# Bidirectional gated recurrence layer followed by a selective-scan layer

A Trainium2 kernel in raw Bass, and a series of changes to it. Each change is traced through the code, then its result is given.

The kernel runs two sequence layers over a 192-channel, 3136-step input held in `x1`; the lines printed most fully are those of the second, a selective scan taken forward over seven chunks of 448 steps and then backward. Each engine runs its own queue: a loop over 336 state pairs issues decay, product, scan, output and sum work, and `side(g)` inserts the planned steps of the normalization, convolution, step size, gate and output projection. Planned tensor jobs take PSUM banks 6 and 7 in turn, and the early ones also banks 0 to 3, which later hold the decays. `c_wt` counts finished jobs and `c_wf[b]` counts the frees of bank b, so a job waits until the earlier user of its bank has been read. Other semaphores order the scan stages, and the sync queue moves rows between DRAM and SBUF.

## The inputs

The reference program's inputs, by name, type and shape:

~~~text
x: float32 [16, 192, 56, 56]
L0_conv_Wk: float32 [192, 192]
L0_conv_Wv: float32 [192, 192]
L0_conv_Wr: float32 [192, 192]
L0_conv_Wo: float32 [192, 192]
L0_conv_ln_g: float32 [192]
L0_conv_ln_b: float32 [192]
L0_conv_w_decay: float32 [192]
L0_conv_u: float32 [192]
L1_conv_g1: float32 [192]
L1_conv_b1: float32 [192]
L1_conv_g2: float32 [192]
L1_conv_b2: float32 [192]
L1_conv_W_in_x: float32 [384, 192]
L1_conv_W_in_z: float32 [384, 192]
L1_conv_conv_w_f: float32 [384, 4]
L1_conv_conv_b_f: float32 [384]
L1_conv_W_xproj_f: float32 [44, 384]
L1_conv_W_dt_f: float32 [384, 12]
L1_conv_dt_bias_f: float32 [384]
L1_conv_A_log_f: float32 [384, 16]
L1_conv_D_f: float32 [384]
L1_conv_conv_w_b: float32 [384, 4]
L1_conv_conv_b_b: float32 [384]
L1_conv_W_xproj_b: float32 [44, 384]
L1_conv_W_dt_b: float32 [384, 12]
L1_conv_dt_bias_b: float32 [384]
L1_conv_A_log_b: float32 [384, 16]
L1_conv_D_b: float32 [384]
L1_conv_W_out: float32 [192, 384]
L1_conv_b_out: float32 [192]
~~~

## The kernel

This version passes the check below. Parts that the changes do not touch are left out, as marked.

~~~python
from contextlib import ExitStack
import concourse.bass as bass
from concourse import mybir
F32 = mybir.dt.float32
ALU = mybir.AluOpType
ACT = mybir.ActivationFunctionType
B, C, L = 16, 192, 3136
CP, CJ = 96, 2
T, NC = 448, 7
EJ = 3
NS = 16
R = 12
CLAMP = 30.0
NI = 2 * NC
NP = NS // 2
PER = EJ * NP
Q = NI * PER
CHUNK = [(0, c) for c in range(NC)] + [(1, c) for c in reversed(range(NC))]
T1 = T + 1
W2 = 2 * T + 1
ON_VECTOR = [[0, 1, 0, 1, 1, 0, 1, 0]] * 3
NV = [0]
for _q in range(Q):
    NV.append(NV[-1] + ON_VECTOR[_q // NP % EJ][_q % NP])
AHEAD, LAG = 2, 2
NB, NH, NPR = 3, 3, 3
NXC, NDT, NDU = 5, 6, 4
DECAY, DUBANK, YBANK, WBANK = (0, 2), 4, 5, (6, 7)
class Waits:
    def __init__(self, e):
        self.e, self.at = e, {}
    def wait_ge(self, sem, value):
        if value > self.at.get(sem.num, 0):
            self.e.wait_ge(sem, value)
            self.at[sem.num] = value
def ch(c):
    return slice(c * T, (c + 1) * T)
def rev(ap, s):
    return ap[:, ::-1] if s else ap
def side_schedule():
    pe, act, dve, pool, sp = [], [], [], [], []
    def conv(i, e, t):
        pe.append((t, "cv", i, e))
        act.extend([(t + 1.9, "c1", i, e), (t + 2.6, "c2", i, e), (t + 3.2, "c3", i, e), (t + 3.9, "c4", i, e)])
        dve.append((t + 4.6, "xc", i, e))
    def step_size(i, e, t):
        pe.append((t, "t", i, e))
        act.extend([(t + 1, "t1", i, e), (t + 2, "t2", i, e), (t + 2.6, "t3", i, e)])
        dve.append((t + (2.9 if CHUNK[i][0] else 3.4), "td", i, e))
        pool.append((t + 4.2, "du", i, e))
        act.append((max(NP * (EJ * i + e) - 2, t + 4.5), "dp", i, e))
    def project(i, t, u, v):
        pe.append((t, "xp", i, 0))
        act.append((t + v, "p1", i, 0))
        sp.append((t + 1.5, "cw", i, 0))
        for e in range(EJ):
            step_size(i, e, t + u[e])
        for G in range(4):
            r = PER * i - NP + 2 * G
            sp.append((max(r + 1, t + 2), "bl", i, G))
            sp.append((max(r + 3, t + 2.1), "cl", i, G))
    def gate(i, e, t):
        pe.append((t, "z", i, e))
        act.extend([(t + 2, "z1", i, e), (t + 2.7, "z2", i, e), (t + 3.3, "z3", i, e), (t + 4, "z4", i, e)])
        pool.append((t + 4.8, "g", i, e))
    for i in range(NI):
        s = CHUNK[i][0]
        t = PER * (i - 1) if i else -60
        if not s:
            act += [(t - 1.7, "ns", i, 0)]
            pe += [(t - 0.2, "n1", i, 0), (t - 0.2, "n1", i, 1), (t + 2.1, "n2", i, 0)]
            act += [(t + 1.5, "nq", i, 0), (t + 1.5, "nq", i, 1), (t + 3.0, "nr", i, 0), (t + 4.6, "xh", i, 0)]
            pool += [(t + 3.4, "nm", i, 0)]
            sp += [(t + 5, "nw", i, 0), (t + 8, "xw", i, 0)]
            for e, (u, v) in enumerate(((4.2, 6.4), (4.3, 7.4), (6.2, 11))):
                pe.append((t + u, "x", i, e))
                act.append((t + u + 1.2, "xe", i, e))
                conv(i, e, t + v)
            project(i, t + 15.6, (1.2, 1.7, 4.7), 1.2)
        else:
            sp += [(t, "xl", i, 0), (t + 15, "nl", i, 0)]
            for e, v in enumerate((1.3, 8.7, 10.7)):
                conv(i, e, t + v)
            project(i, t + 15.6, (1.9, 2.3, 5), 1.5)
            gate(i, 0, t + 21.6)
            gate(i, 1, t + 24)
            gate(i, 2, t + 31)
            for k in range(CJ):
                o = t + 2 * PER + (4, 6)[k]
                pe.append((o, "o", i, k))
                act.append((o + 2.4, "ou", i, k))
            sp.append((o + 3.4, "out", i, 0))
            sp.append((t + PER + 4, "yl", i, 0))
        for e in range(EJ):
            t = NP * (EJ * i + e + 1) + LAG - 1
            if not s:
                act.append((t + 0.9, "ye", i, e))
            else:
                dve.append((t + 1.5, "ye", i, e))
        if not s:
            sp.append((t + 1.5, "ys", i, 0))
    sp += [(PER * (NC - 1) + 6, "dg", 1, 0), (PER * (NI - 1) + 2, "dg", 0, 0)]
    dve += [(PER * (i + 2) + 12 if i < NI - 2 else Q + 5, "st", CHUNK[i][1], 0) for i in range(NC, NI - 1)]
    plans = [sorted(p, key=lambda a: a[0]) for p in (pe, act, dve, pool, sp)]
    jobs, used = {}, {}
    for k, (t, name, i, e) in enumerate(plans[0]):
        banks = WBANK if t >= -10 else [*WBANK, 0, 1, 2, 3]
        b = banks[k % len(banks)]
        jobs[name, i, e] = (k, b, used.get(b, 0))
        used[b] = used.get(b, 0) + 1
        if t < -10:
            first = dict(used)
    return plans, jobs, first
class Steps:
    def __init__(self, plan):
        self.plan, self.next = plan, 0
    def due(self, g):
        while self.next < len(self.plan) and self.plan[self.next][0] < g + 1:
            self.next += 1
            yield self.plan[self.next - 1][1:]
# ... lines 121 to 123 left out
def build(nc, d, ctx):
    def sb(name, shape, dt=F32):
        return ctx.enter_context(nc.sbuf_tensor(name, shape, dt))
    def sem(name):
        return ctx.enter_context(nc.semaphore(name))
    ident = sb("ident", [128, 128])
    grp = sb("grp", [CP, CP])
    ones = sb("ones", [128, 128])
    w0 = sb("w0", [CP, CJ, 3 * C])
    wo = [sb(f"wo{k}", [128, C]) for k in range(2)]
    lnv = sb("lnv", [128, 2, 2])
    wuv = sb("wuv", [128, 2, 4])
    outb = sb("outb", [CP, CJ])
    bout = sb("bout", [CP, CJ])
    half = sb("half", [128, 1])
    cent = sb("cent", [CP, CJ, C])
    wx = sb("wx", [CP, CJ, 384])
    wz = sb("wz", [CP, CJ, 384])
    vec1 = sb("vec1", [CP, 4, CJ])
    wout = sb("wout", [128, EJ, C])
    bxz = sb("bxz", [128, 3, EJ])
    xpw = [sb(f"xpw{s}", [128, EJ, 64]) for s in range(2)]
    wdt = [sb(f"wdt{s}", [R, 384]) for s in range(2)]
    Am = [sb(f"A{s}", [128, EJ, NS]) for s in range(2)]
    diag = sb("diag", [128, EJ, 4, 128])
# ... lines 149 to 159 left out
    ps = ctx.enter_context(nc.psum_tensor("ps", [128, 8, 512], F32))
    s_ld = [sem(f"x_loaded{c}") for c in range(NC)]
    cd = nc.dram_tensor("bc_rows", (2, 2 * NS, T), F32, kind="Internal").ap()
    nd = nc.dram_tensor("x_normed", (NC, CP, CJ, T), F32, kind="Internal").ap()
    xd = nc.dram_tensor("x_projected", (NC + 1, 128, EJ, T), F32, kind="Internal").ap()
    dd = nc.dram_tensor("taps", (2, 128, EJ, 4, 128), F32, kind="Internal").ap()
    yd = nc.dram_tensor("y_forward", (NC, 128, EJ, T), F32, kind="Internal").ap()
    def x_of(x, b):
        return x[bass.ds(b, 1)].rearrange("o (j p) n -> p (o j) n", p=CP)
    loads = [
        (ident, d["c_ident"]), (grp, d["c_grp"]), (ones, d["c_ones"]),
        (cent, d["c_cent"]),
        (w0[:, :, 0:C], d["wk"]), (w0[:, :, C:2 * C], d["wv"]), (w0[:, :, 2 * C:3 * C], d["wr"]),
        (wo[0], d["wo0"]), (wo[1], d["wo1"]), (lnv, d["lnv"]), (wuv[:, :, 0:2], d["wuv"]), (bout, d["b_out"]),
        (wx, d["wx"]), (wz, d["wz"]), (vec1, d["vec1"]), (wout, d["wout"]),
    ]
    for s in range(2):
        loads += [(xpw[s], d[f"xpw{s}"]), (wdt[s], d[f"wdt{s}"]), (Am[s], d[f"alog{s}"]),
                  (vece[s][:, 0:3, :], d[f"vece{s}"]), (tap[:, s, :], d[f"tap{s}"])]
    s_w = sem("weights_loaded")
    s_we = sem("weights_exp")
# ... lines 181 to 184 left out
    with nc.Block() as blk:
        @blk.sync
        def _(e):
            for dst, src in loads:
                e.dma_start(dst[:], src).then_inc(s_w, 16)
            for c in range(NC):
                e.dma_start(x1[:, :, ch(c)], x_of(d["x"], 0)[:, :, ch(c)]).then_inc(s_ld[c], 16)
            e.wait_ge(s_wz, 1)
            e.dma_start(xd[NC][:, :, 0:3], zero[:, :, :]).then_inc(s_wd, 16)
# ... lines 194 to 206 left out
        def _(e):
# ... lines 208 to 210 left out
            e.wait_ge(s_wv, 1)
            e.tensor_tensor(wuv[:, :, 3], wuv[:, :, 2], wuv[:, :, 1], ALU.add).then_inc(s_wv, 1)
            e.wait_ge(s_wv, 2)
            e.tensor_scalar(wuv[:, :, 3], wuv[:, :, 3], 40.0, None, ALU.min, ALU.bypass).then_inc(s_wv, 1)
# ... lines 215 to 262 left out
        def vector(self, e, w, base):
            w.wait_ge(self.t, 1)
            e.tensor_tensor(gs[:, 0, :], mv[:, :, 0], self.pm, ALU.subtract).then_inc(self.v, 1)
            w.wait_ge(self.v, base + 1)
            e.tensor_tensor(gs[:, 1, :], gs[:, 0, :], gs[:, 0, :], ALU.mult).then_inc(self.v, 1)
            w.wait_ge(self.v, base + 2)
            e.tensor_tensor(gs[:, 2, :], mv[:, :, 1], gs[:, 1, :], ALU.add).then_inc(self.v, 1)
            w.wait_ge(self.t, 2)
            e.tensor_scalar(gs[:, 3, :], self.pv, 1e-5, None, ALU.add, ALU.bypass).then_inc(self.v, 1)
            w.wait_ge(self.a, 2)
            e.scalar_tensor_tensor(gs[:, 5, :], self.pm, -1.0, gs[:, 4, :], ALU.mult, ALU.mult).then_inc(self.v, 1)
            return base + 5
# ... lines 275 to 300 left out
    NU = 3 * NC
    MID = NC // 2
    CLOSE = [(MID, MID)] + [(s, c) for s in range(MID + 1, NC) for c in (s, NC - 1 - s)]
    GATES = [(0, MID), (2, MID)]
# ... lines 305 to 335 left out
    KB, VB, JB = 4, 5, (6, 7)
# ... lines 337 to 339 left out
    def seg(ap):
        return ap.rearrange("p (a b) -> p a b", a=2)[:, :, 1:T1]
    def both(ap):
        return ap.rearrange("p (a b) -> p a b", a=2)
# ... lines 344 to 347 left out
    def nth(n, k):
        return 2 + (n - 1) // 2 * 4 + 2 * k + (n - 1) % 2 if n else k
    BANKS = {MID: (JB, JB), MID + 1: (JB, (2, 3)), MID + 2: ((KB, VB), (2, 3)), MID + 3: ((0, 1), JB)}
    def bank(n, k):
        return ps[:, BANKS[CLOSE[n][0]][k][n % 2], 0:T]
    HPOOL = [(MID, 0), (MID, 2), (MID + 1, 0), (MID + 1, 1), (MID + 1, 2), (MID + 2, 0), (MID + 2, 1), (MID + 2, 2),
             (MID + 3, 2)]
    HDVE = [(MID + 3, 0), (MID + 3, 1)]
# ... lines 356 to 391 left out
    ROUNDS = 3 * NC + 12
# ... lines 393 to 412 left out
        def side(g):
            for name, n, k in steps.due(g):
                if name == "h":
                    i = HDVE.index((n, k))
                    a, b, m, units = both_ways(n, k)
                    w.wait_ge(b_y, units)
                    w.wait_ge(b_rg, m + 1)
                    e.tensor_tensor(a, a, b, ALU.add).then_inc(b_hx, 1)
                    w.wait_ge(b_hx, i + 1)
                    e.tensor_tensor(a, a, sg[:, m, :], ALU.mult).then_inc(b_hv, 1)
                    continue
                s, c = CLOSE[n]
                late_rows, f = late(n)
                o = bank(n, 0)
                ha, hm = ys[:, 3 * c, :], ys[late_rows, 3 * s + 2, :]
                if name == "hc":
                    w.wait_ge(b_mn, n + 1)
                    e.tensor_tensor(ha, ha, o, ALU.subtract).then_inc(b_hc, 1)
                    e.tensor_tensor(hm, hm, rev(o[late_rows, :], f), ALU.subtract).then_inc(b_hc, 1)
                if name == "hn":
                    w.wait_ge(b_rs, n + 1)
                    e.tensor_tensor(ha, ha, o, ALU.mult).then_inc(b_hn, 1)
                    e.tensor_tensor(hm, hm, rev(o[late_rows, :], f), ALU.mult).then_inc(b_hn, 1)
                if name == "xo":
                    x = x1[:, k, ch(c)]
                    w.wait_ge(b_op, nth(n, k) + 1)
                    e.scalar_tensor_tensor(x, bank(n, k)[0:CP, :], outb[:, k:k + 1], x, ALU.add, ALU.add).then_inc(b_xo, 1)
                    w.wait_ge(b_xo, nth(n, k) + 1)
                    e.bn_stats(st[:, k, c, :], x).then_inc(b_ag, 1)
# ... lines 442 to 486 left out
        def product(b, m, s, t):
            f, r = x1[:, :, ch(s)], x1[:, :, ch(NC - 1 - s)]
            o = C * m
            for i in range(CJ):
                last = dict(start=i == 0, stop=i == 1)
                if t == 0:
                    k = e.matmul(ps[:, b, 0:T], ws[:, i, o:o + 128], f[:, i, :], **last)
                if t == 1:
                    k = e.matmul(ps[:, b, 0:T], ws[:, i, o:o + 128], rev(r[:, i, :], 1), **last)
                if t == 2:
                    e.matmul(ps[0:64, b, 0:T], ws[:, i, o + 128:o + C], f[:, i, :], **last)
                    k = e.matmul(ps[64:128, b, 0:T], ws[:, i, o + 128:o + C], rev(r[:, i, :], 1), **last)
            return k
# ... lines 500 to 503 left out
        def side(g):
            for name, n, k in steps.due(g):
                if name == "r":
                    t, s = GATES[n]
                    w.wait_ge(b_bi, 2)
                    w.wait_ge(b_rg, n - 1)
                    product(JB[n % 2], 2, s, t).then_inc(b_r, 1)
                    continue
                two = (n, n + 1) if n else (n,)
                s = CLOSE[n][0]
                if name == "mA":
                    w.wait_ge(b_rg, len(GATES))
                    if s < MID + 3:
                        w.wait_ge(b_h, HPOOL.index((s, 1 if s > MID else 0)) + 1)
                    if s == MID + 1:
                        w.wait_ge(b_xo, nth(0, 1) + 1)
                    if s == MID + 2:
                        w.wait_ge(b_kv, NU)
                        w.wait_ge(b_bv, NU)
                    if s == MID + 3:
                        w.wait_ge(b_hv, len(HDVE))
                        w.wait_ge(b_dn, NU)
                    for m in two:
                        e.matmul(bank(m, 0), ones[:, :], ys[:, 3 * CLOSE[m][1], :], start=True, stop=False)
                if name == "mM":
                    gated(w, s)
                    for m in two:
                        rows, f = late(m)
                        e.matmul(bank(m, 0), ones[rows, :], rev(ys[rows, 3 * s + 2, :], f), start=False,
                                 stop=True).then_inc(b_mn, 1)
                if name == "vr":
                    for m in two:
                        w.wait_ge(b_sq, 2 * m + 1)
                        e.matmul(bank(m, 0), ones[:, :], sq[:, 2 * (m % 2), :], start=True, stop=False)
                    for m in two:
                        rows, f = late(m)
                        w.wait_ge(b_sq, 2 * m + 2)
                        e.matmul(bank(m, 0), ones[rows, :], rev(sq[rows, 2 * (m % 2) + 1, :], f), start=False,
                                 stop=True).then_inc(b_vr, 1)
                if name == "o":
                    for m in two:
                        w.wait_ge(b_hn, 2 * m + 2)
                        if k and s == MID + 1:
                            w.wait_ge(b_dn, NU - 1)
                        elif k:
                            w.wait_ge(b_xo, nth(*{MID: (0, 0), MID + 2: (m - 2, 1), MID + 3: (m - 4, 0)}[s]) + 1)
                        e.matmul(bank(m, k)[0:CP, :], wo[0][:, k * CP:(k + 1) * CP], ys[:, 3 * CLOSE[m][1], :],
                                 start=True, stop=False)
                    for m in two:
                        rows, f = late(m)
                        e.matmul(bank(m, k)[0:CP, :], wo[1][rows, k * CP:(k + 1) * CP], rev(ys[rows, 3 * s + 2, :], f),
                                 start=False, stop=True).then_inc(b_op, 1)
# ... lines 556 to 585 left out
        def side(g):
            for name, n, _ in steps.due(g):
                o = ps[:, JB[n % 2], 0:T] if name in ("r1", "r2") else bank(n, 0)
                if name == "r1":
                    w.wait_ge(b_r, n + 1)
                    e.activation(o, o, ACT.Relu, bias=bi[:, 2 + GATES[n][0] // 2:3 + GATES[n][0] // 2]).then_inc(b_r1, 1)
                    w.wait_ge(b_r1, n + 1)
                    e.activation(o, o, ACT.Exp, scale=-1.0, bias=CLAMP).then_inc(b_r2, 1)
                if name == "r2":
                    w.wait_ge(b_r2, n + 1)
                    e.activation(o, o, ACT.Ln, bias=1.0).then_inc(b_r3, 1)
                    w.wait_ge(b_r3, n + 1)
                    e.activation(sg[:, n, :], o, ACT.Exp, scale=-1.0, bias=half[:, :]).then_inc(b_rg, 1)
                if name in ("sq", "rs"):
                    s, c = CLOSE[n]
                    rows, f = late(n)
                if name == "sq":
                    w.wait_ge(b_hc, 2 * n + 2)
                    w.wait_ge(b_vr, n - 1)
                    e.activation(sq[:, 2 * (n % 2), :], ys[:, 3 * c, :], ACT.Square).then_inc(b_sq, 1)
                    e.activation(sq[rows, 2 * (n % 2) + 1, :], ys[rows, 3 * s + 2, :], ACT.Square).then_inc(b_sq, 1)
                if name == "rs":
                    w.wait_ge(b_vr, n + 1)
                    e.activation(o, o, ACT.Ln, bias=eps[:, :]).then_inc(b_rl, 1)
                    w.wait_ge(b_rl, n + 1)
                    e.activation(o, o, ACT.Exp, scale=-0.5).then_inc(b_rs, 1)
# ... lines 612 to 641 left out
    def layer0_pool(e):
        w = Waits(e)
        steps = Steps(plan0_pool)
        def side(g):
            for _, s, k in steps.due(g):
                i = HPOOL.index((s, k))
                a, b, m, units = both_ways(s, k)
                w.wait_ge(b_y, units)
                w.wait_ge(b_rg, m + 1)
                if k == 2:
                    w.wait_ge(s_sw[NC - 1 - s], 32)
                e.tensor_tensor(a, a, b, ALU.add).then_inc(b_ha, 1)
                w.wait_ge(b_ha, i + 1)
                e.tensor_tensor(a, a, sg[:, m, :], ALU.mult).then_inc(b_h, 1)
        for U in range(ROUNDS):
            if U < NU:
# ... lines 658 to 666 left out
                e.tensor_tensor(s1[:, U % 2, 1:T1], Ot[:, 2 * t + s % 2, 0:T], Ot[:, 2 * t + s % 2, 1:T1],
                                ALU.subtract).then_inc(b_s1, 1)
            u = U - 2
            if 0 <= u < NU:
# ... lines 671 to 700 left out
    car = take(EJ, NS)
    tmp = gz[0:CP, :, :]
    plans, jobs, first = side_schedule()
    plan_pe, plan_act, plan_dve, plan_pool, plan_sp = plans
    n1 = Norm("c", (5, 6))
    c_ex, c_rs, c_bv, c_bp, c_sc, c_ca, c_mc, c_sm, c_ya, c_yv = (
        sem("c_" + k) for k in ("decay", "reset", "bprod_v", "bprod_p", "scan", "carry", "mulc", "sum", "yfwd", "ybwd"))
    c_wt = sem("c_job")
    c_wf = [sem(f"c_free{b}") for b in range(8)]
    c_ns, c_nq, c_nr, c_nm = (sem("c_" + k) for k in ("nsc", "nsq", "nrs", "nrm"))
    c_pad, c_xh, c_c1, c_c2, c_c3, c_c4 = (sem("c_" + k) for k in ("pad", "halo", "crel", "cexp", "cln", "csig"))
    c_t1, c_t2, c_t3, c_du, c_dp = (sem("c_" + k) for k in ("tabs", "texp", "tln", "du", "dups"))
    c_z1, c_z2, c_z3, c_z4, c_g = (sem("c_" + k) for k in ("zrel", "zexp", "zln", "zsig", "gate"))
    s_nw, s_xw, s_yw, s_cw, s_dg, s_out = (sem(k) for k in ("n_stored", "xp_stored", "y_stored", "bc_stored",
                                                            "taps_loaded", "x_stored"))
    s_xl, s_nl, s_yl = ([sem(f"{k}{b}") for b in range(2)] for k in ("xp_loaded", "n_loaded", "y_loaded"))
    s_bl, s_cl = ([sem(f"{k}{G}") for G in range(4)] for k in ("b_loaded", "c_loaded"))
    sems1 = [n1.v, n1.t, n1.a, c_ex, c_rs, c_bv, c_bp, c_sc, c_ca, c_mc, c_sm, c_ya, c_yv, c_wt, *c_wf, c_ns,
             c_nq, c_nr, c_nm, c_pad, c_xh, c_c1, c_c2, c_c3, c_c4, c_t1, c_t2, c_t3, c_du,
             c_dp, c_z1, c_z2, c_z3, c_z4, c_g, s_nw, s_xw, s_yw, s_cw, s_dg, s_out, *s_xl, *s_nl, *s_yl, *s_bl, *s_cl]
    def filled(w, name, i, e=0):
        w.wait_ge(c_wt, jobs[name, i, e][0] + 1)
    def bank_of(name, i, e=0):
        return jobs[name, i, e][1]
    def freed(w, name, i, e=0):
        _, b, k = jobs[name, i, e]
        w.wait_ge(c_wf[b], k + 1)
    def pair(q):
        r, p = divmod(q, NP)
        i, e = divmod(r, EJ)
        return r, i, e, p, CHUNK[i][0]
# ... lines 732 to 736 left out
    def product_done(w, q):
        if ON_VECTOR[q // NP % EJ][q % NP]:
            w.wait_ge(c_bv, NV[q + 1])
        else:
            w.wait_ge(c_bp, q + 1 - NV[q + 1])
    def y_free(w, r):
        w.wait_ge(c_ya, min(r, EJ * NC))
        w.wait_ge(c_yv, r - EJ * NC)
    def layer1_tensor(e):
        w = Waits(e)
        n1.tensor(e, w, 0)
        steps = Steps(plan_pe)
        def job(name, i, k):
            _, b, n = jobs[name, i, k]
            w.wait_ge(c_wf[b], n)
            return ps[:, b, 0:T]
        def side(g):
            for name, i, k in steps.due(g):
                s, c = CHUNK[i]
                if name == "n1":
                    w.wait_ge(c_ns, 2 * i + 2)
                    o = job(name, i, k)
                    for j in range(CJ):
                        m = e.matmul(o[0:CP, :], cent[:, j, k * CP:(k + 1) * CP], nrm[:, i % 2, j * T:j * T + T],
                                     start=j == 0, stop=j == 1)
                    m.then_inc(c_wt, 1)
                if name == "n2":
                    w.wait_ge(c_nq, 2 * i + 2)
                    o = job(name, i, k)
                    for j in range(CJ):
                        m = e.matmul(o[0:CP, :], ones[0:CP, 0:CP], tmp[:, j, :], start=j == 0, stop=j == 1)
                    m.then_inc(c_wt, 1)
                if name == "x":
                    w.wait_ge(c_nm, 2 * i + 2)
                    o = job(name, i, k)
                    for j in range(CJ):
                        m = e.matmul(o, wx[:, j, k * 128:(k + 1) * 128], nrm[:, i % 2, j * T:j * T + T], start=j == 0,
                                     stop=j == 1)
                    m.then_inc(c_wt, 1)
                if name == "cv":
                    if s:
                        w.wait_ge(s_xl[i % 2], 32 * ((i - NC) // 2 + 1))
                        w.wait_ge(s_dg, 16)
                    else:
                        freed(w, "x", i, k)
                        w.wait_ge(c_xh, i)
                        w.wait_ge(c_pad, 1)
                    o = job(name, i, k)
                    for q in range(4):
                        h = 3 - q if s else q
                        m = e.matmul(o, diag[:, k, q, :], xh[i % 2][:, k, h:h + T], start=q == 0, stop=q == 3)
                    m.then_inc(c_wt, 1)
                if name == "xp":
                    o = job(name, i, k)
                    for j in range(EJ):
                        r = EJ * i + j
                        freed(w, "cv", i, j)
                        m = e.matmul(o[0:64, :], xpw[s][:, j, :], xc[:, r % NXC, :], start=j == 0, stop=j == EJ - 1)
                    m.then_inc(c_wt, 1)
                if name == "t":
                    freed(w, "xp", i)
                    o = job(name, i, k)
                    e.matmul(o, wdt[s][:, k * 128:(k + 1) * 128], res[0:R, :], start=True, stop=True).then_inc(c_wt, 1)
                if name == "z":
                    w.wait_ge(s_nl[i % 2], 16 * ((i - NC) // 2 + 1))
                    o = job(name, i, k)
                    for j in range(CJ):
                        m = e.matmul(o, wz[:, j, k * 128:(k + 1) * 128], nrm[:, i % 2, j * T:j * T + T], start=j == 0,
                                     stop=j == 1)
                    m.then_inc(c_wt, 1)
                if name == "o":
                    o = job(name, i, k)
                    for j in range(EJ):
                        w.wait_ge(c_yv, EJ * (i - NC) + j + 1)
                        e.matmul(o[0:CP, :], wout[:, j, k * CP:(k + 1) * CP], gy[:, j, :], start=j == 0, stop=False)
                    e.matmul(o[0:CP, :], ident[0:CP, 0:CP], x1[:, k, ch(c)], start=False, stop=True).then_inc(c_wt, 1)
        side(-10)
        for g in range(-2, Q + LAG):
            q = g - LAG
            if 0 <= q < Q:
                r, i, k, p, s = pair(q)
                y = ps[:, YBANK, 0:T]
                if p == 0:
                    y_free(w, r)
                    freed(w, "cv", i, k)
                    e.matmul(y, skipd[:, s, k, :], xc[:, r % NXC, :], start=True, stop=False)
                if s and p == NP - 1:
                    w.wait_ge(s_yl[i % 2], 16 * ((i - NC) // 2 + 1))
                    e.matmul(y, ident[:, :], yf[:, k, :], start=False, stop=False)
                w.wait_ge(c_mc, q + 1)
                for a in range(2):
                    m = e.matmul(y, ident[:, :], pr[:, q % NPR, a * T:a * T + T], start=False,
                                 stop=p == NP - 1 and a == 1)
                m.then_inc(c_sm, 1)
            side(g)
        side(Q + 200)
    def layer1_vector(e):
        w = Waits(e)
        for b in DECAY:
            e.memset(ps[:, b, T:T1], 0.0)
        w.wait_ge(n1.v, n1.vector(e, w, 0))
        e.memset(xh[0][:, :, 0:3], 0.0).then_inc(c_pad, 1)
        steps = Steps(plan_dve)
        def side(g):
            for name, i, k in steps.due(g):
                if name == "st":
                    w.wait_ge(s_ld[i], 16)
                    for j in range(CJ):
                        e.bn_stats(st[:, j, i, :], x1[:, j, ch(i)])
                    continue
                s, c = CHUNK[i]
                r = EJ * i + k
                if name == "xc":
                    w.wait_ge(c_c4, r + 1)
                    b = bank_of("cv", i, k)
                    o = xc[:, r % NXC, :]
                    e.tensor_tensor(o, o, ps[:, b, 0:T], ALU.mult).then_inc(c_wf[b], 1)
                if name == "td":
                    w.wait_ge(c_t3, r + 1)
                    b = bank_of("t", i, k)
                    o = dt[:, r % NDT, :]
                    e.tensor_tensor(o, o, ps[:, b, 0:T], ALU.add).then_inc(c_wf[b], 1)
                if name == "ye":
                    n = EJ * (i - NC) + k
                    w.wait_ge(c_sm, NP * (r + 1))
                    w.wait_ge(c_g, n + 1)
                    if i > NC:
                        filled(w, "o", i - 1, CJ - 1)
                    e.tensor_tensor(gy[:, k, :], gz[:, k, :], ps[:, YBANK, 0:T], ALU.mult).then_inc(c_yv, 1)
        def product(q):
            r, i, k, p, s = pair(q)
            w.wait_ge(c_dp, r + 1)
            w.wait_ge(s_bl[p // 2], 16 * (i + 1))
            w.wait_ge(c_sc, q - NB + 1)
            e.tensor_tensor(two(bb[:, q % NB, :]), ps[:, DUBANK, 0:T].unsqueeze(1).to_broadcast([128, 2, T]),
                            br[:, 2 * p:2 * p + 2, :], ALU.mult).then_inc(c_bv, 1)
        def scan(q):
            r, i, k, p, s = pair(q)
            w.wait_ge(c_ex, 2 * q + 2)
            product_done(w, q)
            w.wait_ge(c_rs, q + 1)
            w.wait_ge(c_mc, q - NH + 1)
            w.wait_ge(c_ca, q - NH + 1)
            n = 2 * p + s
            e.tensor_tensor_scan(rev(hh[:, q % NH, 0:W2], s), rev(decays(q)[:, 0:W2], s), rev(bb[:, q % NB, 0:W2], s),
                                 car[:, k, n:n + 1] if i % NC else 0.0, ALU.mult, ALU.add).then_inc(c_sc, 1)
        side(-10)
        for g in range(-AHEAD, Q):
            if g >= 0:
                scan(g)
            if g + AHEAD < Q and ON_VECTOR[(g + AHEAD) // NP % EJ][(g + AHEAD) % NP]:
                product(g + AHEAD)
            side(g)
        side(Q + 200)
    def layer1_scalar(e):
# ... lines 892 to 895 left out
        def side(g):
            for name, i, k in steps.due(g):
                s, c = CHUNK[i]
                r = EJ * i + k
                if name == "ns":
                    w.wait_ge(n1.v, 5)
                    if i > 1:
                        filled(w, "x", i - 2, EJ - 1)
                        w.wait_ge(s_nw, 16 * (i - 1))
                    for j in range(CJ):
                        e.activation(nrm[:, i % 2, j * T:j * T + T], x1[:, j, ch(c)], ACT.Identity,
                                     scale=gs[:, 4, j:j + 1], bias=gs[:, 5, j:j + 1]).then_inc(c_ns, 1)
                if name == "nq":
                    filled(w, "n1", i, 1)
                    w.wait_ge(c_nm, 2 * i)
                    b = bank_of("n1", i, k)
                    o = ps[0:CP, b, 0:T]
                    e.activation(tmp[:, k, :], o, ACT.Square).then_inc(c_nq, 1)
                    e.activation(nrm[:, i % 2, k * T:k * T + T], o, ACT.Copy).then_inc(c_wf[b], 1)
                if name == "nr":
                    filled(w, "n2", i)
                    b = bank_of("n2", i)
                    rs = tmp[:, 2, :]
                    e.activation(rs, ps[0:CP, b, 0:T], ACT.Ln, bias=eps[0:CP, :]).then_inc(c_wf[b], 1)
                    freed(w, "n2", i)
                    e.activation(rs, rs, ACT.Exp, scale=-0.5).then_inc(c_nr, 1)
                if name == "xh" and i:
                    freed(w, "x", i - 1, EJ - 1)
                    if i > 1:
                        filled(w, "cv", i - 2, EJ - 1)
                    e.activation(xh[i % 2][:, :, 0:3], xh[(i - 1) % 2][:, :, T:T + 3], ACT.Copy).then_inc(c_xh, 1)
                if name == "xe":
                    filled(w, "x", i, k)
# ... lines 929 to 932 left out
                    e.activation(xh[i % 2][:, k, 3:T + 3], ps[:, b, 0:T], ACT.Identity,
                                 bias=bxz[:, 0, k:k + 1]).then_inc(c_wf[b], 1)
                if name == "c1":
                    filled(w, "cv", i, k)
                    if r >= NXC:
                        w.wait_ge(c_sm, NP * (r - NXC) + 1)
                        w.wait_ge(c_du, r - NXC + 1)
                    o = ps[:, bank_of("cv", i, k), 0:T]
                    e.activation(xc[:, r % NXC, :], o, ACT.Identity, bias=vece[s][:, 0, k:k + 1])
                    e.activation(o, o, ACT.Relu, bias=vece[s][:, 3, k:k + 1]).then_inc(c_c1, 1)
                if name == "c2":
                    o = ps[:, bank_of("cv", i, k), 0:T]
                    w.wait_ge(c_c1, r + 1)
                    e.activation(o, o, ACT.Exp, scale=-1.0, bias=CLAMP).then_inc(c_c2, 1)
                if name == "c3":
                    o = ps[:, bank_of("cv", i, k), 0:T]
                    w.wait_ge(c_c2, r + 1)
                    e.activation(o, o, ACT.Ln, bias=1.0).then_inc(c_c3, 1)
                if name == "c4":
                    o = ps[:, bank_of("cv", i, k), 0:T]
                    w.wait_ge(c_c3, r + 1)
                    e.activation(o, o, ACT.Exp, scale=-1.0).then_inc(c_c4, 1)
                if name == "p1":
                    filled(w, "xp", i)
                    b = bank_of("xp", i)
                    if i:
                        w.wait_ge(s_cw, 16 * i)
                        filled(w, "t", i - 1, EJ - 1)
                    e.activation(res[0:64, :], ps[0:64, b, 0:T], ACT.Copy).then_inc(c_wf[b], 1)
                if name == "t1":
                    filled(w, "t", i, k)
                    o = ps[:, bank_of("t", i, k), 0:T]
                    bias = vece[s][:, 1, k:k + 1]
                    w.wait_ge(c_ex, 2 * NP * (r - NDT + 1))
                    w.wait_ge(c_du, r - NDT + 1)
                    e.activation(dt[:, r % NDT, :], o, ACT.Relu, bias=bias)
                    e.activation(o, o, ACT.Abs, bias=bias).then_inc(c_t1, 1)
                if name == "t2":
                    o = ps[:, bank_of("t", i, k), 0:T]
                    w.wait_ge(c_t1, r + 1)
                    e.activation(o, o, ACT.Exp, scale=-1.0).then_inc(c_t2, 1)
                if name == "t3":
                    o = ps[:, bank_of("t", i, k), 0:T]
                    w.wait_ge(c_t2, r + 1)
                    e.activation(o, o, ACT.Ln, bias=1.0).then_inc(c_t3, 1)
                if name == "dp":
                    w.wait_ge(c_du, r + 1)
                    w.wait_ge(c_bv, NV[NP * r])
                    e.activation(ps[:, DUBANK, 0:T], du[:, r % NDU, :], ACT.Copy).then_inc(c_dp, 1)
                if name == "ye":
                    w.wait_ge(c_sm, NP * (r + 1))
                    w.wait_ge(s_yw, 16 * i)
                    e.activation(gy[:, k, :], ps[:, YBANK, 0:T], ACT.Copy).then_inc(c_ya, 1)
                if name == "ou":
                    filled(w, "o", i, k)
                    b = bank_of("o", i, k)
                    e.activation(x1[:, k, ch(c)], ps[0:CP, b, 0:T], ACT.Identity,
                                 bias=bout[:, k:k + 1]).then_inc(c_wf[b], 1)
                if name == "z1":
                    filled(w, "z", i, k)
                    o = ps[:, bank_of("z", i, k), 0:T]
                    if i > NC:
                        w.wait_ge(c_yv, EJ * (i - 1 - NC) + k + 1)
                    w.wait_ge(c_nm, 2 * NC)
                    e.activation(gz[:, k, :], o, ACT.Identity, bias=bxz[:, 1, k:k + 1])
                    e.activation(o, o, ACT.Relu, bias=bxz[:, 2, k:k + 1]).then_inc(c_z1, 1)
                if name == "z2":
                    n = EJ * (i - NC) + k
                    o = ps[:, bank_of("z", i, k), 0:T]
                    w.wait_ge(c_z1, n + 1)
                    e.activation(o, o, ACT.Exp, scale=-1.0, bias=CLAMP).then_inc(c_z2, 1)
                if name == "z3":
                    n = EJ * (i - NC) + k
                    o = ps[:, bank_of("z", i, k), 0:T]
                    w.wait_ge(c_z2, n + 1)
                    e.activation(o, o, ACT.Ln, bias=1.0).then_inc(c_z3, 1)
                if name == "z4":
                    n = EJ * (i - NC) + k
                    b = bank_of("z", i, k)
                    w.wait_ge(c_z3, n + 1)
                    w.wait_ge(c_g, n)
                    e.activation(zs[:, :], ps[:, b, 0:T], ACT.Exp, scale=-1.0).then_inc(c_wf[b], 1)
        def decay(q):
            r, i, k, p, s = pair(q)
            freed(w, "t", i, k)
            if q < 2:
                for b in range(4):
                    w.wait_ge(c_wf[b], first.get(b, 0))
            w.wait_ge(c_sc, q - 1)
            for a in range(2):
                e.activation(two(decays(q))[:, a, :], dt[:, r % NDT, :], ACT.Exp,
                             scale=Am[s][:, k, 2 * p + a:2 * p + a + 1]).then_inc(c_ex, 1)
        def reset(q):
            r, i, k, p, s = pair(q)
            n = 2 * p + 1 - s
            w.wait_ge(c_sc, q - NB + 1)
            if i % NC:
                w.wait_ge(c_ca, q - PER + 1)
            e.activation(bb[:, q % NB, T:T1], car[:, k, n:n + 1] if i % NC else zero[:, 0, 0:1],
                         ACT.Copy).then_inc(c_rs, 1)
        def carry(q):
            r, i, k, p, s = pair(q)
            w.wait_ge(c_sc, q + 1)
            h = hh[:, q % NH, :]
            e.activation(car[:, k, 2 * p:2 * p + 2], h[:, 0:T1 + 1:T1] if s else h[:, T - 1:W2:T1],
                         ACT.Copy).then_inc(c_ca, 1)
        side(-10)
        for g in range(-1, Q + 1):
# ... lines 1041 to 1047 left out
    def layer1_pool(e):
        for q in sems0:
            e.sem_clear(range(q.num, q.num + 1))
        w = Waits(e)
        steps = Steps(plan_pool)
        def side(g):
            for name, i, k in steps.due(g):
                r = EJ * i + k
                if name == "nm":
                    w.wait_ge(c_nr, i + 1)
                    freed(w, "n1", i, 1)
                    for j in range(CJ):
                        o = nrm[:, i % 2, j * T:j * T + T]
                        e.tensor_tensor(o, o, tmp[:, 2, :], ALU.mult).then_inc(c_nm, 1)
                if name == "du":
                    freed(w, "t", i, k)
                    freed(w, "cv", i, k)
                    w.wait_ge(c_dp, r - NDU + 1)
                    w.wait_ge(c_bp, NP * (r - NDU + 1) - NV[NP * max(r - NDU + 1, 0)])
                    e.tensor_tensor(du[:, r % NDU, :], dt[:, r % NDT, :], xc[:, r % NXC, :],
                                    ALU.mult).then_inc(c_du, 1)
                if name == "g":
                    freed(w, "z", i, k)
                    e.tensor_tensor(gz[:, k, :], gz[:, k, :], zs[:, :], ALU.mult).then_inc(c_g, 1)
        def product(q):
            r, i, k, p, s = pair(q)
            w.wait_ge(c_du, r + 1)
            w.wait_ge(s_bl[p // 2], 16 * (i + 1))
            w.wait_ge(c_sc, q - NB + 1)
            e.tensor_tensor(two(bb[:, q % NB, :]), du[:, r % NDU, :].unsqueeze(1).to_broadcast([128, 2, T]),
                            br[:, 2 * p:2 * p + 2, :], ALU.mult).then_inc(c_bp, 1)
        def output(q):
            r, i, k, p, s = pair(q)
            w.wait_ge(c_sc, q + 1)
            w.wait_ge(s_cl[p // 2], 16 * (i + 1))
            w.wait_ge(c_sm, q - NPR + 1)
            e.tensor_tensor(pr[:, q % NPR, :].rearrange("p (a b) -> p a b", a=2), two(hh[:, q % NH, :]),
                            cr[:, 2 * p:2 * p + 2, :], ALU.mult).then_inc(c_mc, 1)
        side(-10)
        for g in range(-AHEAD, Q + 1):
# ... lines 1088 to 1093 left out
    def layer1_sync(e, xnext, xout):
        w = Waits(e)
        for name, i, k in Steps(plan_sp).due(Q + 200):
# ... lines 1097 to 1101 left out
            if name == "nw":
                w.wait_ge(c_nm, 2 * i + 2)
                e.dma_start(nd[c], nrm[:, i % 2, :].rearrange("p (j t) -> p j t", j=CJ)).then_inc(s_nw, 16)
            if name == "nl":
                w.wait_ge(s_nw, 16 * NC)
# ... lines 1107 to 1148 left out
            if name == "out":
# ... lines 1150 to 1152 left out
                w.wait_ge(s_out, 16 * (i - NC + 1))
                e.dma_start(x1[:, :, ch(c)], xnext[:, :, ch(c)]).then_inc(s_ld[c], 16)
        w.wait_ge(s_out, 16 * NC)
        w.wait_ge(s_dg, 32)
# ... lines 1157 to 1181 left out
def kernel(**inputs):
# ... lines 1183 to 1186 left out
    l0, l1 = "L0_conv_", "L1_conv_"
    def wt(a, p):
        t = a.T
        return np.ascontiguousarray(t.reshape(t.shape[0] // p, p, t.shape[1]).transpose(1, 0, 2))
    def cols(names, p):
        return np.ascontiguousarray(np.stack([v[n].reshape(-1, p).T for n in names], axis=1))
    def tiles(names):
        return np.ascontiguousarray(np.stack(
            [np.stack([v[n][0:128], np.concatenate([v[n][128:]] * 2)], axis=1) for n in names], axis=1))
    arrays = {
        "x": np.concatenate([v["x"].reshape(B, C, L), np.zeros((1, C, L), v["x"].dtype)]),
        "c_ident": np.eye(128, dtype=np.float32),
        "c_grp": np.kron(np.eye(CP // 6), np.ones((6, 6)) / 6).astype(np.float32),
        "c_cent": wt((np.eye(C) - np.full((C, C), 1.0 / C)).astype(np.float32), CP),
        "c_ones": np.full((128, 128), 1.0 / C, np.float32),
        "wk": wt(v[l0 + "Wk"], CP), "wv": wt(v[l0 + "Wv"], CP),
        "wr": wt(v[l0 + "Wr"], CP), "wo0": np.ascontiguousarray(v[l0 + "Wo"].T[0:128]),
        "wo1": np.ascontiguousarray(np.concatenate([v[l0 + "Wo"].T[128:]] * 2)),
        "lnv": tiles([l0 + "ln_g", l0 + "ln_b"]),
        "wuv": np.ascontiguousarray(tiles([l0 + "w_decay", l0 + "u"]).transpose(0, 2, 1)),
        "b_out": np.ascontiguousarray(v[l1 + "b_out"].reshape(CJ, CP).T),
        "wx": wt(v[l1 + "W_in_x"], CP), "wz": wt(v[l1 + "W_in_z"], CP),
        "vec1": cols([l1 + "g1", l1 + "b1", l1 + "g2", l1 + "b2"], CP),
# ... lines 1210 to 1224 left out
    d = {k: nc.dram_tensor("in_" + k, a.shape, mybir.dt.from_np(a.dtype), kind="ExternalInput").ap()
         for k, a in arrays.items()}
    d["out"] = nc.dram_tensor("out_0", (B, C, L), F32, kind="ExternalOutput").ap()
# ... lines 1228 to 1231 left out
~~~

## The check

Each version is built for the chip and then run in the instruction-level simulator with its race detector on. The run must end, and the outputs must be finite and agree with the reference within bounds. A version can fail by a data race (a PSUM bank conflict among them), a semaphore race, a deadlock, NaN or inf, wrong values, a read of memory that it has not written, or a refusal by the build. The simulator fills memory that was never written with NaN and refuses most reads of bytes that still belong to an earlier tile.

## Change 1, to the kernel above

~~~diff
--- before.py
+++ after.py
@@ -88,8 +88,8 @@
             for k in range(CJ):
                 o = t + 2 * PER + (4, 6)[k]
                 pe.append((o, "o", i, k))
-                act.append((o + 2.4, "ou", i, k))
-            sp.append((o + 3.4, "out", i, 0))
+                act.append((o + 2, "ou", i, k))
+            sp.append((o + 3, "out", i, 0))
             sp.append((t + PER + 4, "yl", i, 0))
         for e in range(EJ):
             t = NP * (EJ * i + e + 1) + LAG - 1
~~~

The change moves the "ou" step in `plan_act` and the "out" step in `plan_sp` 0.4 earlier. Two things are to be checked: whether every step that frees the bank needed by tensor job "o" can run without a later entry of the scalar queue, and whether the "out" store reads `x1` only after both "ou" writes of that chunk.

`plan_pe` is untouched, so `jobs` keeps its banks and counts. In a period T0 = 24m, "o" of chunk m-1 stands at T0+4 and T0+6. `WBANK` alternates, so the first "o" takes the bank of "z" (m, 1), freed by scalar "z4" at T0+4. The second takes that of "cv" (m+1, 0), freed by vector "xc" after scalar "c4" at T0+5.2. Where "cv" is absent, in the last two periods, the earlier users are "z" or "o" jobs whose "z4" and "ou" are planned sooner.

The "ou" entries go from T0+6.4 and T0+8.4 to T0+6 and T0+8, behind all of these and within the same integer step of `due`. The one entry passed is "dp" (m, 1), also at T0+6. It serves pairs from 24m+8, and "o" at T0+4 follows pairs up to T0+2 only. No later scalar entry is needed.

"out" goes from T0+9.4 to T0+9. No other `plan_sp` entry lies between, so the sync order is the same. Each "ou" still adds its `c_wf[b]` count on the instruction that writes `x1`, and the waits of "out", which are left out of the print, are not changed.

Verdict: it passes the check.

Result: the version passed the check.

## Change 2, on top of change 1

~~~diff
--- before.py
+++ after.py
@@ -46,8 +46,8 @@
     def step_size(i, e, t):
         pe.append((t, "t", i, e))
         act.extend([(t + 1, "t1", i, e), (t + 2, "t2", i, e), (t + 2.6, "t3", i, e)])
-        dve.append((t + (2.9 if CHUNK[i][0] else 3.4), "td", i, e))
-        pool.append((t + 4.2, "du", i, e))
+        dve.append((t + 2.9, "td", i, e))
+        pool.append((t + 3.9, "du", i, e))
         act.append((max(NP * (EJ * i + e) - 2, t + 4.5), "dp", i, e))
     def project(i, t, u, v):
         pe.append((t, "xp", i, 0))
@@ -104,11 +104,11 @@
     plans = [sorted(p, key=lambda a: a[0]) for p in (pe, act, dve, pool, sp)]
     jobs, used = {}, {}
     for k, (t, name, i, e) in enumerate(plans[0]):
-        banks = WBANK if t >= -10 else [*WBANK, 0, 1, 2, 3]
+        banks = WBANK if t >= 0 else [*WBANK, 0, 1, 2, 3]
         b = banks[k % len(banks)]
         jobs[name, i, e] = (k, b, used.get(b, 0))
         used[b] = used.get(b, 0) + 1
-        if t < -10:
+        if t < 0:
             first = dict(used)
     return plans, jobs, first
 class Steps:
@@ -832,10 +832,10 @@
         side(Q + 200)
     def layer1_vector(e):
         w = Waits(e)
+        w.wait_ge(n1.v, n1.vector(e, w, 0))
+        e.memset(xh[0][:, :, 0:3], 0.0).then_inc(c_pad, 1)
         for b in DECAY:
             e.memset(ps[:, b, T:T1], 0.0)
-        w.wait_ge(n1.v, n1.vector(e, w, 0))
-        e.memset(xh[0][:, :, 0:3], 0.0).then_inc(c_pad, 1)
         steps = Steps(plan_dve)
         def side(g):
             for name, i, k in steps.due(g):
~~~

The change advances "td" and "du", lets tensor jobs planned from -10 up to 0 use banks 0 to 3 and counts them in `first`, and moves the `DECAY` memsets after `n1.vector`. Two things are to be checked: whether column `T` of the `DECAY` banks is zero before any scan reads it, and whether every free counted in `first` can occur before `decay` waits for it.

The two `DECAY` memsets stand on the vector queue ahead of `side(-10)` and of every `scan`, and tensor jobs write columns `0:T` only. Column 448 is zero for the scans.

"n1" of chunk 1, at -0.2, has k = 13 and 14; 14 % 6 = 2 picks bank 0, so `first[0]` becomes 3. Its third free is scalar "nq", planned at 1.5 on the queue that also issues `decay(0)`. If the loop, whose body is left out, issues `decay(0)` first, that is a second fault, a wait its own queue must satisfy, but it lies in the pair loop, after chunk 0's jobs.

The memsets break first. Tensor job k = 2, "n2" of chunk 0, writes bank 0. It waits for `c_nq >= 2`; its bank wait is 0, which `Waits` does not emit. That chain runs back through "nq", "n1" and "ns" to `n1.v >= 5`, and the five increments now precede the memsets. `c_pad` also precedes them, and they carry no `then_inc`. Nothing orders the vector write of bank 0, column 448, before the matmul. The Trainium skill's PSUM page makes two engines in one bank and quadrant a collision even on different bytes: a data race.

Verdict: it fails with a data race.

Result: the version failed with a data race.

~~~text
PsumBankConflict: PSUM bank conflict (core 0): PE WRITE(ps) and the earlier DVE WRITE(ps) both use PSUM bank 0, partitions 0-31, and nothing orders them: the earlier instruction is DVE instruction #258 and engine PE is only synchronized with DVE instructions through #256. Two engines may not access one 2048-byte PSUM bank within the same 32-partition quadrant at the same time, reads included and whether or not their bytes overlap (here partitions 0-127 on DVE and 0-95 on PE): the bank is one single-ported RAM per partition and the hardware does not arbitrate. On trn2 the NEFF runs to completion and NRT reports TRAINIUM_NC_ERROR_TYPE_PSUM_COLLISION (NRT_EXEC_COMPLETED_WITH_ERR, code 1004), a colliding read can return corrupted data and a colliding Activation or DVE write is mostly dropped; measured for every pairing of a PE write, an Activation read or write and a DVE read or write in one block, clean across quadrants and across banks. Order the two with a semaphore wait, or put them on different banks. (neuron-cc's scheduler fences such pairs, in a pass concourse does not run; Tile serializes the accesses to each PSUM bank.)
[cut]
~~~

## Change 3, to the kernel above

~~~diff
--- before.py
+++ after.py
@@ -68,8 +68,9 @@
         t = PER * (i - 1) if i else -60
         if not s:
             act += [(t - 1.7, "ns", i, 0)]
-            pe += [(t - 0.2, "n1", i, 0), (t - 0.2, "n1", i, 1), (t + 2.1, "n2", i, 0)]
-            act += [(t + 1.5, "nq", i, 0), (t + 1.5, "nq", i, 1), (t + 3.0, "nr", i, 0), (t + 4.6, "xh", i, 0)]
+            dve += [(t + 1.0, "nc", i, 0)]
+            pe += [(t - 0.2, "n1", i, 0), (t + 2.1, "n2", i, 0)]
+            act += [(t + 1.9, "nq", i, 0), (t + 3.0, "nr", i, 0), (t + 4.6, "xh", i, 0)]
             pool += [(t + 3.4, "nm", i, 0)]
             sp += [(t + 5, "nw", i, 0), (t + 8, "xw", i, 0)]
             for e, (u, v) in enumerate(((4.2, 6.4), (4.3, 7.4), (6.2, 11))):
@@ -104,7 +105,7 @@
     plans = [sorted(p, key=lambda a: a[0]) for p in (pe, act, dve, pool, sp)]
     jobs, used = {}, {}
     for k, (t, name, i, e) in enumerate(plans[0]):
-        banks = WBANK if t >= -10 else [*WBANK, 0, 1, 2, 3]
+        banks = WBANK if t >= 0 else [*WBANK, 0, 1, 2, 3]
         b = banks[k % len(banks)]
         jobs[name, i, e] = (k, b, used.get(b, 0))
         used[b] = used.get(b, 0) + 1
@@ -168,7 +169,6 @@
         return x[bass.ds(b, 1)].rearrange("o (j p) n -> p (o j) n", p=CP)
     loads = [
         (ident, d["c_ident"]), (grp, d["c_grp"]), (ones, d["c_ones"]),
-        (cent, d["c_cent"]),
         (w0[:, :, 0:C], d["wk"]), (w0[:, :, C:2 * C], d["wv"]), (w0[:, :, 2 * C:3 * C], d["wr"]),
         (wo[0], d["wo0"]), (wo[1], d["wo1"]), (lnv, d["lnv"]), (wuv[:, :, 0:2], d["wuv"]), (bout, d["b_out"]),
         (wx, d["wx"]), (wz, d["wz"]), (vec1, d["vec1"]), (wout, d["wout"]),
@@ -707,7 +707,7 @@
         sem("c_" + k) for k in ("decay", "reset", "bprod_v", "bprod_p", "scan", "carry", "mulc", "sum", "yfwd", "ybwd"))
     c_wt = sem("c_job")
     c_wf = [sem(f"c_free{b}") for b in range(8)]
-    c_ns, c_nq, c_nr, c_nm = (sem("c_" + k) for k in ("nsc", "nsq", "nrs", "nrm"))
+    c_ns, c_nc, c_nq, c_nr, c_nm = (sem("c_" + k) for k in ("nsc", "ncen", "nsq", "nrs", "nrm"))
     c_pad, c_xh, c_c1, c_c2, c_c3, c_c4 = (sem("c_" + k) for k in ("pad", "halo", "crel", "cexp", "cln", "csig"))
     c_t1, c_t2, c_t3, c_du, c_dp = (sem("c_" + k) for k in ("tabs", "texp", "tln", "du", "dups"))
     c_z1, c_z2, c_z3, c_z4, c_g = (sem("c_" + k) for k in ("zrel", "zexp", "zln", "zsig", "gate"))
@@ -715,7 +715,7 @@
                                                             "taps_loaded", "x_stored"))
     s_xl, s_nl, s_yl = ([sem(f"{k}{b}") for b in range(2)] for k in ("xp_loaded", "n_loaded", "y_loaded"))
     s_bl, s_cl = ([sem(f"{k}{G}") for G in range(4)] for k in ("b_loaded", "c_loaded"))
-    sems1 = [n1.v, n1.t, n1.a, c_ex, c_rs, c_bv, c_bp, c_sc, c_ca, c_mc, c_sm, c_ya, c_yv, c_wt, *c_wf, c_ns,
+    sems1 = [n1.v, n1.t, n1.a, c_ex, c_rs, c_bv, c_bp, c_sc, c_ca, c_mc, c_sm, c_ya, c_yv, c_wt, *c_wf, c_ns, c_nc,
              c_nq, c_nr, c_nm, c_pad, c_xh, c_c1, c_c2, c_c3, c_c4, c_t1, c_t2, c_t3, c_du,
              c_dp, c_z1, c_z2, c_z3, c_z4, c_g, s_nw, s_xw, s_yw, s_cw, s_dg, s_out, *s_xl, *s_nl, *s_yl, *s_bl, *s_cl]
     def filled(w, name, i, e=0):
@@ -757,8 +757,7 @@
                     w.wait_ge(c_ns, 2 * i + 2)
                     o = job(name, i, k)
                     for j in range(CJ):
-                        m = e.matmul(o[0:CP, :], cent[:, j, k * CP:(k + 1) * CP], nrm[:, i % 2, j * T:j * T + T],
-                                     start=j == 0, stop=j == 1)
+                        m = e.matmul(o[0:CP, :], ones[0:CP, 0:CP], nrm[:, i % 2, j * T:j * T + T], start=j == 0, stop=j == 1)
                     m.then_inc(c_wt, 1)
                 if name == "n2":
                     w.wait_ge(c_nq, 2 * i + 2)
@@ -832,10 +831,10 @@
         side(Q + 200)
     def layer1_vector(e):
         w = Waits(e)
+        w.wait_ge(n1.v, n1.vector(e, w, 0))
+        e.memset(xh[0][:, :, 0:3], 0.0).then_inc(c_pad, 1)
         for b in DECAY:
             e.memset(ps[:, b, T:T1], 0.0)
-        w.wait_ge(n1.v, n1.vector(e, w, 0))
-        e.memset(xh[0][:, :, 0:3], 0.0).then_inc(c_pad, 1)
         steps = Steps(plan_dve)
         def side(g):
             for name, i, k in steps.due(g):
@@ -846,6 +845,13 @@
                     continue
                 s, c = CHUNK[i]
                 r = EJ * i + k
+                if name == "nc":
+                    filled(w, "n1", i)
+                    b = bank_of("n1", i)
+                    o = nrm[:, i % 2, 0:T]
+                    e.tensor_tensor(o, o, ps[0:CP, b, 0:T], ALU.subtract).then_inc(c_nc, 1)
+                    o = nrm[:, i % 2, T:2 * T]
+                    e.tensor_tensor(o, o, ps[0:CP, b, 0:T], ALU.subtract).then_inc(c_wf[b], 1)
                 if name == "xc":
                     w.wait_ge(c_c4, r + 1)
                     b = bank_of("cv", i, k)
@@ -906,12 +912,11 @@
                         e.activation(nrm[:, i % 2, j * T:j * T + T], x1[:, j, ch(c)], ACT.Identity,
                                      scale=gs[:, 4, j:j + 1], bias=gs[:, 5, j:j + 1]).then_inc(c_ns, 1)
                 if name == "nq":
-                    filled(w, "n1", i, 1)
+                    freed(w, "n1", i)
+                    w.wait_ge(c_nc, i + 1)
                     w.wait_ge(c_nm, 2 * i)
-                    b = bank_of("n1", i, k)
-                    o = ps[0:CP, b, 0:T]
-                    e.activation(tmp[:, k, :], o, ACT.Square).then_inc(c_nq, 1)
-                    e.activation(nrm[:, i % 2, k * T:k * T + T], o, ACT.Copy).then_inc(c_wf[b], 1)
+                    for j in range(CJ):
+                        e.activation(tmp[:, j, :], nrm[:, i % 2, j * T:j * T + T], ACT.Square).then_inc(c_nq, 1)
                 if name == "nr":
                     filled(w, "n2", i)
                     b = bank_of("n2", i)
@@ -1055,7 +1060,7 @@
                 r = EJ * i + k
                 if name == "nm":
                     w.wait_ge(c_nr, i + 1)
-                    freed(w, "n1", i, 1)
+                    freed(w, "n1", i)
                     for j in range(CJ):
                         o = nrm[:, i % 2, j * T:j * T + T]
                         e.tensor_tensor(o, o, tmp[:, 2, :], ALU.mult).then_inc(c_nm, 1)
@@ -1197,7 +1202,6 @@
         "x": np.concatenate([v["x"].reshape(B, C, L), np.zeros((1, C, L), v["x"].dtype)]),
         "c_ident": np.eye(128, dtype=np.float32),
         "c_grp": np.kron(np.eye(CP // 6), np.ones((6, 6)) / 6).astype(np.float32),
-        "c_cent": wt((np.eye(C) - np.full((C, C), 1.0 / C)).astype(np.float32), CP),
         "c_ones": np.full((128, 128), 1.0 / C, np.float32),
         "wk": wt(v[l0 + "Wk"], CP), "wv": wt(v[l0 + "Wv"], CP),
         "wr": wt(v[l0 + "Wr"], CP), "wo0": np.ascontiguousarray(v[l0 + "Wo"].T[0:128]),
~~~

The change replaces the `cent` matmuls with one mean matmul and a vector step "nc", widens the early bank range, drops the `cent` load and moves the `DECAY` memsets. Two things are to be checked: whether "nq" reads `nrm` only after both subtractions, and whether any job planned from -10 up to 0 takes a bank of 0 to 3 that `decay` overwrites without waiting.

"nc" subtracts the "n1" bank from `nrm[:, i % 2, 0:T]` and adds one to `c_nc`; its second subtraction, on `T:2 * T`, adds one to `c_wf[b]`. "nq" waits for `freed(w, "n1", i)`, the second, and for `c_nc` at i + 1, the first. `ones` holds 1/192 and two 96-row matmuls accumulate, so the bank holds the channel mean. Both halves are centred before `ACT.Square` reads them.

Chunk 0 now has 12 tensor jobs, k = 0 to 11, planned from -60.2 to -39.7. Only "n1" of chunk 1, at -0.2, falls between -10 and 0. It has k = 12, and 12 % 6 and 12 % 2 are both 0, so either list gives bank 6. No such job takes a bank that `decay` writes.

The memsets now follow `n1.vector`. The first writers of banks 0 and 2 are "x" jobs k = 2 and 4, behind `c_nm`, "nr", "n2", "nq" and so "nc". "nc" is behind the memsets in a vector queue that the Trainium skill's PSUM page calls strict FIFO, which orders them.

Verdict: it passes the check.

Result: the version passed the check.

## Change 4, on top of change 3

~~~diff
--- before.py
+++ after.py
@@ -46,8 +46,8 @@
     def step_size(i, e, t):
         pe.append((t, "t", i, e))
         act.extend([(t + 1, "t1", i, e), (t + 2, "t2", i, e), (t + 2.6, "t3", i, e)])
-        dve.append((t + (2.9 if CHUNK[i][0] else 3.4), "td", i, e))
-        pool.append((t + 4.2, "du", i, e))
+        dve.append((t + 2.9, "td", i, e))
+        pool.append((t + 3.9, "du", i, e))
         act.append((max(NP * (EJ * i + e) - 2, t + 4.5), "dp", i, e))
     def project(i, t, u, v):
         pe.append((t, "xp", i, 0))
@@ -89,8 +89,8 @@
             for k in range(CJ):
                 o = t + 2 * PER + (4, 6)[k]
                 pe.append((o, "o", i, k))
-                act.append((o + 2.4, "ou", i, k))
-            sp.append((o + 3.4, "out", i, 0))
+                dve.append((o + 1.5, "ou", i, k))
+            sp.append((o + 2.5, "out", i, 0))
             sp.append((t + PER + 4, "yl", i, 0))
         for e in range(EJ):
             t = NP * (EJ * i + e + 1) + LAG - 1
@@ -109,7 +109,7 @@
         b = banks[k % len(banks)]
         jobs[name, i, e] = (k, b, used.get(b, 0))
         used[b] = used.get(b, 0) + 1
-        if t < -10:
+        if t < 0:
             first = dict(used)
     return plans, jobs, first
 class Steps:
@@ -137,7 +137,6 @@
     outb = sb("outb", [CP, CJ])
     bout = sb("bout", [CP, CJ])
     half = sb("half", [128, 1])
-    cent = sb("cent", [CP, CJ, C])
     wx = sb("wx", [CP, CJ, 384])
     wz = sb("wz", [CP, CJ, 384])
     vec1 = sb("vec1", [CP, 4, CJ])
@@ -807,8 +806,9 @@
                     o = job(name, i, k)
                     for j in range(EJ):
                         w.wait_ge(c_yv, EJ * (i - NC) + j + 1)
-                        e.matmul(o[0:CP, :], wout[:, j, k * CP:(k + 1) * CP], gy[:, j, :], start=j == 0, stop=False)
-                    e.matmul(o[0:CP, :], ident[0:CP, 0:CP], x1[:, k, ch(c)], start=False, stop=True).then_inc(c_wt, 1)
+                        m = e.matmul(o[0:CP, :], wout[:, j, k * CP:(k + 1) * CP], gy[:, j, :],
+                                     start=j == 0, stop=j == EJ - 1)
+                    m.then_inc(c_wt, 1)
         side(-10)
         for g in range(-2, Q + LAG):
             q = g - LAG
@@ -869,6 +869,12 @@
                     if i > NC:
                         filled(w, "o", i - 1, CJ - 1)
                     e.tensor_tensor(gy[:, k, :], gz[:, k, :], ps[:, YBANK, 0:T], ALU.mult).then_inc(c_yv, 1)
+                if name == "ou":
+                    filled(w, "o", i, k)
+                    b = bank_of("o", i, k)
+                    x = x1[:, k, ch(c)]
+                    e.scalar_tensor_tensor(x, ps[0:CP, b, 0:T], bout[:, k:k + 1], x, ALU.add,
+                                           ALU.add).then_inc(c_wf[b], 1)
         def product(q):
             r, i, k, p, s = pair(q)
             w.wait_ge(c_dp, r + 1)
@@ -988,11 +994,6 @@
                     w.wait_ge(c_sm, NP * (r + 1))
                     w.wait_ge(s_yw, 16 * i)
                     e.activation(gy[:, k, :], ps[:, YBANK, 0:T], ACT.Copy).then_inc(c_ya, 1)
-                if name == "ou":
-                    filled(w, "o", i, k)
-                    b = bank_of("o", i, k)
-                    e.activation(x1[:, k, ch(c)], ps[0:CP, b, 0:T], ACT.Identity,
-                                 bias=bout[:, k:k + 1]).then_inc(c_wf[b], 1)
                 if name == "z1":
                     filled(w, "z", i, k)
                     o = ps[:, bank_of("z", i, k), 0:T]
~~~

The change moves "ou" to the vector engine, where it adds `x1` instead of the `ident` matmul, advances "td" and "du", extends `first`, and removes `cent`. Two things are to be checked: whether vector steps ahead of "ou" include every vector release that job "o" depends on, and whether `x1` holds the unmodified residual when "ou" reads it and the finished sum when "out" stores it.

With T0 = 24m, "o" of chunk m-1 stands at T0+4 and T0+6; the vector plan has "ye" (m-1, 2) at T0+2.5, "ou" at T0+5.5 and T0+7.5, and "xc" (m+1, 0) at T0+5.9. The first "o" needs that "ye" and the bank of "z" (m, 1), freed by scalar "z4". That "z" took the bank of "t" (m, 2), freed by "td" at T0-0.5. The second "o" takes the bank of "cv" (m+1, 0), freed by "xc" at T0+5.9, ahead of its own "ou". In the last two periods, without "cv", the banks come from "z" or an earlier "ou". Every vector release is ahead.

"o" now leaves only the `wout` products in its bank. "ou" computes (bank + `bout`) + x and writes x in place. The reload of `x1` follows the chunk's store through `s_out`, so the residual is intact. "out" moves from T0+9.4 to T0+8.5, past no sync entry, and "ou" still adds to `c_wf[b]` on the instruction that writes the sum; the waits of "out", which are left out of the print, are not changed.

In `first`, "n1" of chunk 1 (k = 12, bank 6) leaves banks 0 to 3 at 2.

Verdict: it passes the check.

Result: the version passed the check.

## Change 5, on top of change 4

~~~diff
--- before.py
+++ after.py
@@ -806,9 +806,8 @@
                     o = job(name, i, k)
                     for j in range(EJ):
                         w.wait_ge(c_yv, EJ * (i - NC) + j + 1)
-                        m = e.matmul(o[0:CP, :], wout[:, j, k * CP:(k + 1) * CP], gy[:, j, :],
-                                     start=j == 0, stop=j == EJ - 1)
-                    m.then_inc(c_wt, 1)
+                        e.matmul(o[0:CP, :], wout[:, j, k * CP:(k + 1) * CP], gy[:, j, :], start=j == 0, stop=False)
+                    e.matmul(o[0:CP, :], ident[0:CP, 0:CP], x1[:, k, ch(c)], start=False, stop=True).then_inc(c_wt, 1)
         side(-10)
         for g in range(-2, Q + LAG):
             q = g - LAG
@@ -831,10 +830,10 @@
         side(Q + 200)
     def layer1_vector(e):
         w = Waits(e)
+        for b in DECAY:
+            e.memset(ps[:, b, T:T1], 0.0)
         w.wait_ge(n1.v, n1.vector(e, w, 0))
         e.memset(xh[0][:, :, 0:3], 0.0).then_inc(c_pad, 1)
-        for b in DECAY:
-            e.memset(ps[:, b, T:T1], 0.0)
         steps = Steps(plan_dve)
         def side(g):
             for name, i, k in steps.due(g):
~~~

The change restores the `ident` matmul of `x1` at the end of job "o", and moves the `DECAY` memsets back ahead of `n1.vector`. Two things are to be checked: whether job "o" and the vector step "ou" together add `x1` exactly once, and whether column `T` of the `DECAY` banks is still zero when the scans read it.

Job "o" runs three `wout` matmuls, the first with `start` true, and then multiplies `ident[0:CP, 0:CP]` by `x1[:, k, ch(c)]` with `start=False`. `c_ident` is `np.eye(128)`, so the bank ends as the projection plus `x1`, and `c_wt` is incremented there. The vector step "ou" is left as the version it starts from has it: after `filled(w, "o", i, k)` it takes `x = x1[:, k, ch(c)]`, computes (bank + `bout`) + x and writes the sum back over x.

`x1` therefore becomes the projection plus `bout` plus twice the residual. The wait on `c_wt` orders the tensor read of `x1` before the vector write, so there is no race. The excess is one whole `x1`, in both halves k of all seven backward chunks.

The memsets stand first in `layer1_vector`, ahead of `n1.vector` and every scan on the vector queue; the Trainium skill's PSUM page calls that queue strict FIFO. Tensor jobs write columns `0:T`, so column 448 stays zero and the scans are right. The stored output is wrong by the residual added a second time.

Verdict: it gives wrong values.

Result: the version gave wrong values.

~~~text
output 0 (16, 192, 56, 56): relative error 9.957e-01 (under 2e-2 is asked for); farthest at (2, 166, 28, 44): 11.584831237792969 for 5.840663909912109
~~~
